# Reordered hand-over from the last state-space scan steps to expert routing, across the Vector, Scalar and Tensor engines

A Trainium2 kernel in raw Bass, reviewed for correctness before it was run.

## The reference

~~~python
import numpy as np
import jax
import jax.numpy as jnp
def _softmax(x, axis=-1):
    return jax.nn.softmax(x, axis=axis)
def _gelu(x):
    return jax.nn.gelu(x, approximate=True)
def _silu(x):
    return jax.nn.silu(x)
def _sigmoid(x):
    return jax.nn.sigmoid(x)
def _layernorm(x, axis=-1, eps=1e-05):
    m = jnp.mean(x, axis=axis, keepdims=True)
    v = jnp.var(x, axis=axis, keepdims=True)
    return (x - m) / jnp.sqrt(v + eps)
def _scatter_add(tgt, idx, src, axis=0):
    return tgt.at[idx].add(src)
def _segment_sum(src, seg, n):
    return jax.ops.segment_sum(src, seg, n)
kernel_name = 'mk_decoder_postln_d1_seqx_r8_9dc3cb'
def setup_inputs(seed: int=0):
    np.random.seed(seed)
    _w = jnp.asarray
    def _rec_inputs():
        import jax
        import jax.numpy as jnp
        _rk = jax.random.key(seed)
        x = 4.136e-05 + 0.9999 * jax.random.normal(jax.random.fold_in(_rk, 1), (4, 256, 256), jnp.float32)
        _lenS = 256 - jax.random.randint(jax.random.fold_in(_rk, 7), (4,), 0, max(1, 256 // 4) + 1, jnp.int32)
        _lenS2 = 256 - jax.random.randint(jax.random.fold_in(_rk, 8), (4,), 0, max(1, 256 // 4) + 1, jnp.int32)
        _ctx_1024P = jax.random.normal(jax.random.fold_in(_rk, 11), (4, 16, 128), jnp.float32)
        _ctx_1024c = jax.random.dirichlet(jax.random.fold_in(_rk, 511), 0.3 * jnp.ones((16,), jnp.float32), (4, 256))
        _ctx_1024t = jnp.einsum('bsk,bkd->bsd', _ctx_1024c, _ctx_1024P)
        _ctx_1024t = _ctx_1024t * jax.lax.rsqrt(jnp.mean(jnp.square(_ctx_1024t)) + 1e-12) * 0.953939
        ctx_1024 = -0.000292821 + 1.00034 * (_ctx_1024t + 0.3 * jax.random.normal(jax.random.fold_in(_rk, 611), (4, 256, 128), jnp.float32))
        return (x, ctx_1024)
    x, ctx_1024 = _rec_inputs()
    def _L0_attn_setup():
        import jax, jax.numpy as jnp
        import numpy as np
        HIDDEN = 256
        HEADS = 16
        HEAD_DIM = HIDDEN // HEADS
        key = jax.random.key(seed)
        kx, kq, kk, kv, ko = jax.random.split(key, 5)
        s = 1.0 / np.sqrt(HIDDEN)
        return {'x': jax.random.normal(kx, (2, 256, HIDDEN), dtype=jnp.float32), 'Wq': jax.random.normal(kq, (HIDDEN, HIDDEN), dtype=jnp.float32) * s, 'Wk': jax.random.normal(kk, (HIDDEN, HIDDEN), dtype=jnp.float32) * s, 'Wv': jax.random.normal(kv, (HIDDEN, HIDDEN), dtype=jnp.float32) * s, 'Wo': jax.random.normal(ko, (HIDDEN, HIDDEN), dtype=jnp.float32) * s}
    _L0_attn_all = _L0_attn_setup()
    _L0_attn_in = {k: v for k, v in _L0_attn_all.items() if k in ('Wq', 'Wk', 'Wv', 'Wo')}
    del _L0_attn_all
    def _L0_xattn_setup():
        import jax, jax.numpy as jnp
        import numpy as np
        import math
        B, L, DM = (2, 256, 128)
        DS, DC, EXP = (16, 4, 2)
        DI = EXP * DM
        DR = math.ceil(DM / 16)
        DT_MIN, DT_MAX, DT_FLOOR = (0.001, 0.1, 0.0001)
        def _ssm_forward(hidden_states, z, in_proj_w, conv_w, conv_b, x_proj_w, dt_proj_w, dt_proj_b, A_log, D):
            b = hidden_states.shape[0]
            x = jnp.einsum('ed,bld->bel', in_proj_w, hidden_states)
            xp = jnp.pad(x, ((0, 0), (0, 0), (DC - 1, 0)))
            xc = jax.lax.conv_general_dilated(xp, conv_w[:, None, :], window_strides=(1,), padding='VALID', dimension_numbers=('NCH', 'OIH', 'NCH'), feature_group_count=DI)
            u = jax.nn.silu(xc + conv_b[None, :, None])
            x_dbl = jnp.einsum('ke,bel->bkl', x_proj_w, u)
            dt_lo = x_dbl[:, :DR]
            Bm = x_dbl[:, DR:DR + DS]
            Cm = x_dbl[:, DR + DS:]
            delta = jax.nn.softplus(jnp.einsum('er,brl->bel', dt_proj_w, dt_lo) + dt_proj_b[None, :, None])
            A = -jnp.exp(A_log)
            def step(state, xs):
                d_t, B_t, C_t, u_t = xs
                dA = jnp.exp(d_t[..., None] * A)
                state = state * dA + (d_t * u_t)[..., None] * B_t[:, None, :]
                y_t = jnp.einsum('ben,bn->be', state, C_t)
                return (state, y_t)
            xs = (jnp.moveaxis(delta, -1, 0), jnp.moveaxis(Bm, -1, 0), jnp.moveaxis(Cm, -1, 0), jnp.moveaxis(u, -1, 0))
            state0 = jnp.zeros((b, DI, DS), delta.dtype)
            _, ys = jax.lax.scan(step, state0, xs)
            y = jnp.moveaxis(ys, 0, -1)
            y = y + D[None, :, None] * u
            y = y * jax.nn.silu(z)
            return jnp.swapaxes(y, 1, 2)
        key = jax.random.key(seed)
        ks = jax.random.split(key, 8)
        hidden_states = jax.random.normal(ks[0], (B, L, DM), jnp.float32)
        z = jax.random.normal(ks[1], (B, DI, L), jnp.float32)
        in_proj_w = jax.random.normal(ks[2], (DI, DM), jnp.float32) * DM ** (-0.5)
        conv_w = jax.random.normal(ks[3], (DI, DC), jnp.float32) * DC ** (-0.5)
        conv_b = jnp.zeros((DI,), jnp.float32)
        x_proj_w = jax.random.normal(ks[4], (DR + 2 * DS, DI), jnp.float32) * DI ** (-0.5)
        dt_std = DR ** (-0.5)
        dt_proj_w = jax.random.uniform(ks[5], (DI, DR), jnp.float32, -dt_std, dt_std)
        dt = jnp.exp(jax.random.uniform(ks[6], (DI,), jnp.float32) * (math.log(DT_MAX) - math.log(DT_MIN)) + math.log(DT_MIN))
        dt = jnp.clip(dt, DT_FLOOR)
        dt_proj_b = dt + jnp.log(-jnp.expm1(-dt))
        A_log = jnp.log(jnp.broadcast_to(jnp.arange(1, DS + 1, dtype=jnp.float32), (DI, DS)))
        D = jnp.ones((DI,), jnp.float32)
        return dict(hidden_states=hidden_states, z=z, in_proj_w=in_proj_w, conv_w=conv_w, conv_b=conv_b, x_proj_w=x_proj_w, dt_proj_w=dt_proj_w, dt_proj_b=dt_proj_b, A_log=A_log, D=D)
    _L0_xattn_all = _L0_xattn_setup()
    _L0_xattn_in = {k: v for k, v in _L0_xattn_all.items() if k in ('in_proj_w', 'conv_w', 'conv_b', 'x_proj_w', 'dt_proj_w', 'dt_proj_b', 'A_log', 'D')}
    del _L0_xattn_all
    def _L0_ffn_setup():
        import jax, jax.numpy as jnp
        import numpy as np
        NUM_EXPERTS = 8
        TOP_K = 2
        HIDDEN = 256
        INTER = 512
        GATE_MULT = 0.5
        DOWN_MULT = 0.25
        key = jax.random.key(seed)
        k1, k2, k3, k4, k5 = jax.random.split(key, 5)
        s_h = 1.0 / np.sqrt(HIDDEN)
        s_i = 1.0 / np.sqrt(INTER)
        return {'hidden_states': jax.random.normal(k1, (4, 256, HIDDEN), dtype=jnp.float32), 'w_router': jax.random.normal(k2, (HIDDEN, NUM_EXPERTS), dtype=jnp.float32) * s_h, 'w_gate': jax.random.normal(k3, (NUM_EXPERTS, HIDDEN, INTER), dtype=jnp.float32) * s_h, 'w_up': jax.random.normal(k4, (NUM_EXPERTS, HIDDEN, INTER), dtype=jnp.float32) * s_h, 'w_down': jax.random.normal(k5, (NUM_EXPERTS, INTER, HIDDEN), dtype=jnp.float32) * s_i}
    _L0_ffn_all = _L0_ffn_setup()
    _L0_ffn_in = {k: v for k, v in _L0_ffn_all.items() if k in ('w_router', 'w_gate', 'w_up', 'w_down')}
    del _L0_ffn_all
    return {'x': x, 'ctx_1024': ctx_1024, 'L0_attn_Wq': _L0_attn_in['Wq'], 'L0_attn_Wk': _L0_attn_in['Wk'], 'L0_attn_Wv': _L0_attn_in['Wv'], 'L0_attn_Wo': _L0_attn_in['Wo'], 'L0_xattn_in_proj_w': _L0_xattn_in['in_proj_w'], 'L0_xattn_conv_w': _L0_xattn_in['conv_w'], 'L0_xattn_conv_b': _L0_xattn_in['conv_b'], 'L0_xattn_x_proj_w': _L0_xattn_in['x_proj_w'], 'L0_xattn_dt_proj_w': _L0_xattn_in['dt_proj_w'], 'L0_xattn_dt_proj_b': _L0_xattn_in['dt_proj_b'], 'L0_xattn_A_log': _L0_xattn_in['A_log'], 'L0_xattn_D': _L0_xattn_in['D'], 'L0_ffn_w_router': _L0_ffn_in['w_router'], 'L0_ffn_w_gate': _L0_ffn_in['w_gate'], 'L0_ffn_w_up': _L0_ffn_in['w_up'], 'L0_ffn_w_down': _L0_ffn_in['w_down']}
def reference(x, ctx_1024, L0_attn_Wq, L0_attn_Wk, L0_attn_Wv, L0_attn_Wo, L0_xattn_in_proj_w, L0_xattn_conv_w, L0_xattn_conv_b, L0_xattn_x_proj_w, L0_xattn_dt_proj_w, L0_xattn_dt_proj_b, L0_xattn_A_log, L0_xattn_D, L0_ffn_w_router, L0_ffn_w_gate, L0_ffn_w_up, L0_ffn_w_down):
    import jax
    import jax.numpy as jnp
    def _L0_attn_ref(x, Wq, Wk, Wv, Wo):
        import jax, jax.numpy as jnp
        import numpy as np
        HIDDEN = 256
        HEADS = 16
        HEAD_DIM = HIDDEN // HEADS
        b, s, _ = x.shape
        def split_heads(t):
            return t.reshape(b, s, HEADS, HEAD_DIM).transpose(0, 2, 1, 3)
        Q = split_heads(x @ Wq.T)
        K = split_heads(x @ Wk.T)
        V = split_heads(x @ Wv.T)
        scores = jnp.einsum('bhqd,bhkd->bhqk', Q, K) / jnp.sqrt(jnp.float32(HEAD_DIM))
        causal = jnp.tril(jnp.ones((s, s), dtype=bool))
        scores = jnp.where(causal, scores, jnp.float32(-jnp.inf))
        attn = jax.nn.softmax(scores, axis=-1)
        out = jnp.einsum('bhqk,bhkd->bhqd', attn, V)
        out = out.transpose(0, 2, 1, 3).reshape(b, s, HIDDEN)
        return out @ Wo.T
    def _L0_xattn_ref(hidden_states, z, in_proj_w, conv_w, conv_b, x_proj_w, dt_proj_w, dt_proj_b, A_log, D):
        import jax, jax.numpy as jnp
        import numpy as np
        import math
        B, L, DM = (2, 256, 128)
        DS, DC, EXP = (16, 4, 2)
        DI = EXP * DM
        DR = math.ceil(DM / 16)
        DT_MIN, DT_MAX, DT_FLOOR = (0.001, 0.1, 0.0001)
        def _ssm_forward(hidden_states, z, in_proj_w, conv_w, conv_b, x_proj_w, dt_proj_w, dt_proj_b, A_log, D):
            b = hidden_states.shape[0]
            x = jnp.einsum('ed,bld->bel', in_proj_w, hidden_states)
            xp = jnp.pad(x, ((0, 0), (0, 0), (DC - 1, 0)))
            xc = jax.lax.conv_general_dilated(xp, conv_w[:, None, :], window_strides=(1,), padding='VALID', dimension_numbers=('NCH', 'OIH', 'NCH'), feature_group_count=DI)
            u = jax.nn.silu(xc + conv_b[None, :, None])
            x_dbl = jnp.einsum('ke,bel->bkl', x_proj_w, u)
            dt_lo = x_dbl[:, :DR]
            Bm = x_dbl[:, DR:DR + DS]
            Cm = x_dbl[:, DR + DS:]
            delta = jax.nn.softplus(jnp.einsum('er,brl->bel', dt_proj_w, dt_lo) + dt_proj_b[None, :, None])
            A = -jnp.exp(A_log)
            def step(state, xs):
                d_t, B_t, C_t, u_t = xs
                dA = jnp.exp(d_t[..., None] * A)
                state = state * dA + (d_t * u_t)[..., None] * B_t[:, None, :]
                y_t = jnp.einsum('ben,bn->be', state, C_t)
                return (state, y_t)
            xs = (jnp.moveaxis(delta, -1, 0), jnp.moveaxis(Bm, -1, 0), jnp.moveaxis(Cm, -1, 0), jnp.moveaxis(u, -1, 0))
            state0 = jnp.zeros((b, DI, DS), delta.dtype)
            _, ys = jax.lax.scan(step, state0, xs)
            y = jnp.moveaxis(ys, 0, -1)
            y = y + D[None, :, None] * u
            y = y * jax.nn.silu(z)
            return jnp.swapaxes(y, 1, 2)
        return _ssm_forward(hidden_states, z, in_proj_w, conv_w, conv_b, x_proj_w, dt_proj_w, dt_proj_b, A_log, D)
    def _L0_ffn_ref(hidden_states, w_router, w_gate, w_up, w_down):
        import jax, jax.numpy as jnp
        import numpy as np
        NUM_EXPERTS = 8
        TOP_K = 2
        HIDDEN = 256
        INTER = 512
        GATE_MULT = 0.5
        DOWN_MULT = 0.25
        orig_shape = hidden_states.shape
        x = hidden_states.reshape(-1, orig_shape[-1])
        router_logits = x @ w_router
        probs = jax.nn.softmax(router_logits, axis=-1)
        top_vals, top_idx = jax.lax.top_k(probs, TOP_K)
        out = jnp.zeros_like(x)
        for e in range(NUM_EXPERTS):
            w_e = jnp.sum(jnp.where(top_idx == e, top_vals, 0.0), axis=-1)
            g = x @ w_gate[e] * GATE_MULT
            u = x @ w_up[e]
            h = jax.nn.silu(g) * u @ w_down[e] * DOWN_MULT
            out = out + w_e[:, None] * h
        return out.reshape(orig_shape)
    x = _layernorm(x + _L0_attn_ref(x, L0_attn_Wq, L0_attn_Wk, L0_attn_Wv, L0_attn_Wo), axis=-1)
    x = _layernorm(x + _L0_xattn_ref(ctx_1024, x, L0_xattn_in_proj_w, L0_xattn_conv_w, L0_xattn_conv_b, L0_xattn_x_proj_w, L0_xattn_dt_proj_w, L0_xattn_dt_proj_b, L0_xattn_A_log, L0_xattn_D), axis=-1)
    x = _layernorm(x + _L0_ffn_ref(x, L0_ffn_w_router, L0_ffn_w_gate, L0_ffn_w_up, L0_ffn_w_down), axis=-1)
    return x
_drawn_inputs = setup_inputs
def setup_inputs(seed=0):
    import zlib
    import numpy as np
    out = dict(_drawn_inputs(seed))
    spreads = {'L0_xattn_conv_b': (0.0, 0.1), 'L0_xattn_D': (1.0, 0.2)}
    factors = {'L0_xattn_dt_proj_w': 6.418, 'L0_xattn_dt_proj_b': 2.69}
    for name, (base, spread) in spreads.items():
        noise = np.random.default_rng([zlib.crc32(name.encode()), seed]).standard_normal(out[name].shape)
        drawn = base * np.exp(spread * noise) if base else spread * noise
        out[name] = jnp.asarray(drawn.astype(out[name].dtype))
    for name, factor in factors.items():
        out[name] = (out[name] * factor).astype(out[name].dtype)
    return out
~~~

## The kernel before

This version passed the check below.

Parts that the change does not touch are left out, as marked.

~~~python
from contextlib import ExitStack
import concourse.bass as bass
from concourse import mybir
F32 = mybir.dt.float32
F32R = mybir.dt.float32r
BF16 = mybir.dt.bfloat16
U32 = mybir.dt.uint32
I32 = mybir.dt.int32
ALU = mybir.AluOpType
ACT = mybir.ActivationFunctionType
AX_X = mybir.AxisListType.X
P = 128
LN_EPS = 1e-5
MASKED = -1e38
GATE_MULT = 0.5
DOWN_MULT = 0.25
BANK = 512
class Chain:
    def __init__(self, engine, semaphore):
        self.engine, self.semaphore, self.base, self.n = engine, semaphore, 0, 0
    def at(self, base):
        self.base, self.n = base, 0
# ... lines 23 to 56 left out
):
    B, S, HID = x.shape
    DM = ctx_in.shape[2]
    DI, DC = conv_w.shape
    DS = A_log.shape[1]
    DR = dt_proj_w.shape[1]
    NE, _, INTER = w_gate.shape
    HEADS = 16
    HD = HID // HEADS
    QC = S // P
    FC = HID // P
    NT = B * QC
    T = B * S
    HALVES = DI // P
    IC = INTER // P
    SCORE = P + S
    SCALE = float(HD) ** -0.5
    BC = 2 * DS
    NP = DS // 2
    STEPS = B * NP
    TH = T // BANK
    BH = B // TH
    GROUPS = 4
    GH = HEADS // GROUPS
    TOPK = 2
    PICKS = TOPK * NT
    SLOTS = TOPK * T // P + NE - 1
    EXPERT = 3 * FC * INTER
    EARLY = 5
    KNOWN = NT - QC
    SPARE = SLOTS * P
    DA, ST, CR, PR = 3, 5, 4, 8
    assert DM == P and DI == S == HID and QC == FC == HALVES == 2 and HD == 16 and BC == 32 and TH == 2
    with ExitStack() as stack:
        def sb(name, shape, dt=F32):
            return stack.enter_context(nc.sbuf_tensor(name, shape, dt))
        def sem(name):
            return stack.enter_context(nc.semaphore(name))
        def wide(view):
            return view.rearrange("p (o n) -> p o n", o=1)
        x2_rows = nc.dram_tensor("x2_rows", [T, HID], F32)
        z_out = nc.dram_tensor("z_out", [SPARE + TOPK * T, HID], F32)
        c_dram = nc.dram_tensor("c_dram", [DS, T], F32)
# ... lines 100 to 182 left out
        XG, YG = 3, 3
# ... lines 184 to 223 left out
        psS = stack.enter_context(nc.psum_tensor("psS", [P, 4, BANK], F32))
        psD = stack.enter_context(nc.psum_tensor("psD", [P, 2, BANK], F32))
        psB, psY = psD[:, 0, :], psD[:, 1, :]
        psT = stack.enter_context(nc.psum_tensor("psT", [P, BANK], F32))
        psO = stack.enter_context(nc.psum_tensor("psO", [P, BANK], F32))
# ... lines 229 to 293 left out
        def _(sp):
# ... lines 295 to 318 left out
            def load_c(g):
                b, m = divmod(g, NP)
                if g >= CR:
                    sp.wait_ge(hC_rdy, g - CR + 1)
                rows = c_dram[2 * m:2 * m + 2, b * S:(b + 1) * S].rearrange("(o n) s -> o n s", o=1)
                sp.dma_start(c_rows[:, g % CR], rows.broadcast_to([P, 2, S])).then_inc(ld_c[g % CR], 16)
            def load_expert(e):
                for i, w in enumerate((w_gate, w_up)):
# ... lines 327 to 338 left out
            for b in range(B):
# ... lines 340 to 349 left out
                if b + 2 < B:
                    load_x(b + 2)
            sp.wait_ge(scanned, 2 * STEPS)
            load_expert(EARLY)
            sp.wait_ge(attn_ps, B)
            sp.wait_ge(y_sum, sums(STEPS - 2))
            load_expert(NE - 1)
            sp.wait_ge(y_sum, sums(STEPS))
            for e in range(EARLY + 1, NE - 1):
                load_expert(e)
# ... lines 360 to 374 left out
        def _(pool):
# ... lines 376 to 415 left out
            def inverse_deviation(k, n, done, count):
# ... lines 417 to 421 left out
                link(pool.tensor_tensor(rstd[:, n], rstd[:, n], exponent[:], ALU.pow))
                pool.tensor_tensor(shift[:, n], shift[:, n], rstd[:, n], ALU.mult).then_inc(rstd_rdy, 1)
            def inverse_deviation_only(k, n):
                pool.wait_ge(var_rdy, k + 1)
                link(pool.tensor_scalar(rstd[:, n], mv[:, n, :, 1], LN_EPS, None, ALU.add))
                pool.tensor_tensor(rstd[:, n], rstd[:, n], exponent[:], ALU.pow).then_inc(rstd_rdy, 1)
            def multiply_c(g):
                pool.wait_ge(ld_c[g % CR], 16 * (g // CR + 1))
                pool.wait_ge(scanned, 2 * g + 2)
                pool.tensor_tensor(states[:, g % ST], states[:, g % ST], c_rows[:, g % CR].rearrange(
                    "p n (o s) -> p n o s", o=1).broadcast_to([P, 2, HALVES, S]), ALU.mult).then_inc(hC_rdy, 1)
                pool.wait_ge(hC_rdy, g + 1)
                b, m = divmod(g, NP)
                if m == NP - 1:
# ... lines 436 to 443 left out
                else:
                    pool.wait_ge(y_sum, sums(g))
                pool.tensor_tensor(y_sb[:, b % 2], y_sb[:, b % 2], states[:, g % ST, 0], ALU.add).then_inc(y_sum, 1)
            def gate_output(b):
                pool.wait_ge(folded, b + 1)
                pool.wait_ge(gx_rdy, b + 1)
                pool.tensor_tensor(y_sb[:, b % 2], y_sb[:, b % 2], gx[:, b % 2], ALU.mult).then_inc(gated_rdy, 1)
            link(pool.memset(exponent[:], -0.5))
            for b in range(B):
# ... lines 453 to 479 left out
            pool.tensor_tensor(marks[:, 1], in_slot, iota_row[:, SLOTS:SLOTS + PICKS].rearrange(
                "p (k o) -> p k o", o=1).broadcast_to([P, PICKS, SLOTS]), ALU.mult).then_inc(marks_pool, 1)
            def gather(s):
                if s >= XG:
# ... lines 484 to 507 left out
        def _(act):
# ... lines 509 to 581 left out
            def decay(g):
                b, m = divmod(g, NP)
                if g >= DA:
                    act.wait_ge(scanned, 2 * (g - DA) + 2)
                else:
                    act.wait_ge(zeroed, 1 + DA)
# ... lines 588 to 607 left out
            def exponentials(G, r):
                H = GH * G + r
# ... lines 610 to 615 left out
            def take_probT(G, j):
                act.wait_ge(probT_ps, 3 * G + j + 1)
                if G > 0:
                    act.wait_ge(pv_ps, G)
                act.copy(probT[:, j], psT[:].rearrange("p (h n) -> p h n", h=GH)).then_inc(psT_taken, 1)
            def take_o(G):
                act.wait_ge(pv_ps, G + 1)
                act.copy(oT_sb[:], psO[:, 0:S]).then_inc(o_rdy, 1)
            def take_oT(b):
                act.wait_ge(oT_ps, b + 1)
                act.copy(hT, two(psT[:])).then_inc(psT_taken, 1)
            def normalise_rows(k, src, n, done, count):
                act.wait_ge(rstd_rdy, k + 1)
                for q in range(QC):
                    ins = act.activation(src(q), src(q), ACT.Identity, bias=shift[:, n, q:q + 1], scale=rstd[:, n, q:q + 1])
                ins.then_inc(done, count)
            def x1_of(b):
                return lambda q: x1[:, b % 2, q]
            def tiles(t):
                return lambda q: x_sb[:, 2 * t + q]
            def half_tanh(b):
                act.wait_ge(x1_rdy, b + 1)
                act.activation(gx[:, b % 2], x1[:, b % 2], ACT.Tanh, scale=0.5).then_inc(tanh_rdy, 1)
            def take_x2T(b):
                act.wait_ge(x2T_ps, b + 1)
                act.copy(x2T[:], two(psT[:])).then_inc(psT_taken, 1)
            act.wait_ge(du_rdy, 1)
            decay(0)
            for b in range(B):
                f = b - 1
                for m in range(NP):
# ... lines 647 to 651 left out
                    G = GROUPS * b + m
# ... lines 653 to 664 left out
                    if m == 0 and f >= 0:
                        normalise_rows(2 * f, x1_of(f), 0, x1_rdy, 1)
                        half_tanh(f)
                    elif m == 4:
                        if f >= 0:
                            normalise_rows(2 * f + 1, tiles(f), 1, x2_rdy, 1)
                        if b + 1 < B:
                            take_xT(b + 1)
                        if b < B - 1:
                            skip(b + 1)
                    elif m == 5 and f >= 0:
                        take_x2T(f)
                    elif m == 6:
                        if b + 1 < B:
                            take_q(b + 1)
                        take_oT(b)
                    elif m == 7 and b + 1 < B:
                        take_k(b + 1)
                        take_v(b + 1)
            normalise_rows(2 * (B - 1), x1_of(B - 1), 0, x1_rdy, 1)
            half_tanh(B - 1)
            def shifted_exponentials(part, lo, hi):
                act.wait_ge(shifted, part + 1)
                act.activation(probs[:, lo:hi], probs[:, lo:hi], ACT.Exp).then_inc(lexp_rdy, 1)
            shifted_exponentials(0, 0, KNOWN)
            take_x2T(B - 1)
            shifted_exponentials(1, KNOWN, NT)
            act.wait_ge(in_slot_rdy, 1)
            act.activation(marks[:, 0], in_slot, ACT.Identity, scale=iota_col[:]).then_inc(marks_act, 1)
            def take_rows(s):
                act.wait_ge(xgT_ps, s + 1)
                if s >= 2:
                    act.wait_ge(up_ps, s - 1)
                act.copy(xgT[:, s % 2], psT[:, 0:FC * P].rearrange("p (k n) -> p k n", k=FC)).then_inc(xgT_rdy, 1)
            def gate(s):
                act.wait_ge(gate_ps, s + 1)
                if s >= 2:
                    act.wait_ge(h_rdy, s - 1)
                act.activation(silu_g[:, s % 2], psS[:, s % 2, :], ACT.Silu, scale=GATE_MULT).then_inc(silu_rdy, 1)
            def take_y(s):
                act.wait_ge(down_ps, s + 1)
                if s >= YG:
                    act.wait_ge(z_stored[s % YG], 16 * (s // YG))
                act.copy(y_rows[:, s % YG], y_bank(s)).then_inc(y_rdy, 1)
# ... lines 709 to 726 left out
            def final_norm(t):
                n = t % 2
                act.wait_ge(rstd_rdy, 2 * B + t + 1)
                if t < NT // QC - 1:
                    act.activation(x_sb[:, 2 * t], x_sb[:, 2 * t], ACT.Identity, bias=shift[:, n, 0:1], scale=rstd[:, n, 0:1])
# ... lines 732 to 736 left out
        def _(dve):
# ... lines 738 to 744 left out
            link(dve.tensor_reduce(hmask[:], hsum[:].rearrange("p (g a) -> p a g", a=2), AX_X, ALU.add))
            dve.tensor_scalar(hmask[:], hmask[:], SCALE, None, ALU.mult).then_inc(pick_rdy, 1)
            dve.wait_ge(winT_ps, 1)
            dve.tensor_copy(winT, psO[:, 0:DI]).then_inc(winT_rdy, 1)
# ... lines 749 to 768 left out
            def take_bc(th):
# ... lines 770 to 772 left out
                dve.tensor_copy(bc_parts[:, cols], bank).then_inc(bc_hi_rdy, 1)
                dve.tensor_scalar(bc_half[0:BC, cols], bank[0:BC, :], 0.5, None, ALU.mult).then_inc(half_rdy, 1)
                dve.wait_ge(bc_hi_rdy, th + 1)
                dve.tensor_tensor(bc_r[0:3 * BC, cols], bank, bc_parts[:, cols], ALU.subtract).then_inc(bc_rest_rdy, 1)
# ... lines 777 to 786 left out
            def finish_delta(b):
                dve.wait_ge(fixed_rdy, b + 1)
                dve.wait_ge(log_rdy, b // BH + 1)
                link(dve.tensor_tensor(delta[:, b], delta[:, b], of_batch(e_log, b), ALU.add))
                dve.tensor_tensor(du[:, b], delta[:, b], u_sb[:, b], ALU.mult).then_inc(du_rdy, 1)
            def take_first_q():
                dve.wait_ge(q_ps, 1)
                for a in range(2):
                    dve.tensor_scalar(q_m[:, a], two(psO[:]), hmask[:, a:a + 1], None, ALU.mult).then_inc(q_rdy, 1)
            def take_first_k():
                dve.wait_ge(k_ps, 1)
# ... lines 798 to 809 left out
            dve.wait_ge(ld_small, 16 * 3)
            dve.tensor_scalar(vec_sb[:, 1, :], vec_sb[:, 1, :], 0.5, None, ALU.mult).then_inc(D_rdy, 1)
            take_bc(0)
            positive_part(0)
# ... lines 814 to 821 left out
            def multiply_b(g):
# ... lines 823 to 825 left out
                for n in range(2):
                    dve.wait_ge(b_ps, 2 * g + n + 1)
                    dve.tensor_tensor(halves(psD[:, n, :]), du[:, b], halves(psD[:, n, :]), ALU.mult).then_inc(b_used, 1)
            def scan(g):
                if g >= ST:
                    if by_tensor(g - ST):
                        dve.wait_ge(last_ps, g // NP)
                    else:
                        dve.wait_ge(y_sum, sums(g - ST + 1))
                for n in range(2):
                    dve.wait_ge(b_used, 2 * g + n + 1)
                    dve.wait_ge(dA_rdy, 4 * g + 2 * n + 2)
                    dve.tensor_tensor_scan(
                        states[:, g % ST, n].rearrange("p h s -> p (h s)"), dA[:, g % DA, n].rearrange("p h s -> p (h s)"),
                        psD[:, n, :], 0.0, ALU.mult, ALU.add).then_inc(scanned, 1)
            def maxima(G):
                dve.wait_ge(score_ps, G + 1)
                dve.tensor_reduce(negmax[:, G % 2, 0], psS[:, :, 0:P], AX_X, ALU.max, negate=True)
                dve.tensor_reduce(negmax[:, G % 2, 1], psS[:, :, P:SCORE], AX_X, ALU.max, negate=True).then_inc(max_rdy, 1)
            def normalise(G):
# ... lines 846 to 849 left out
                dve.tensor_tensor(
                    o_sb[:, :, t * P:(t + 1) * P].rearrange("p q (r a d) -> p q r a d", a=2, d=HD)[:, :, :, a],
                    back[:, :, :, 0:HD], recip[:].rearrange("p q (r o) -> p q r o", o=1).broadcast_to([P, QC, GH, HD]),
                    ALU.mult).then_inc(norm_rdy, 1)
            def norm_stats(k, src, n=0):
                if k >= 2:
                    dve.wait_ge(rstd_rdy, k - 1)
                for q in range(QC):
                    dve.bn_stats(stats[:, q], src(q))
# ... lines 859 to 861 left out
                ins.then_inc(var_rdy, 1)
            def x1_of(b):
                return lambda q: x1[:, b % 2, q]
            def tiles(t):
                return lambda q: x_sb[:, 2 * t + q]
            def residual(b):
                dve.wait_ge(attn_ps, b + 1)
                dve.tensor_tensor(x1[:, b % 2], two(psS[:, 0, :]), x_in[:, b % 2], ALU.add).then_inc(res_rdy, 1)
                dve.wait_ge(res_rdy, b + 1)
                norm_stats(2 * b, x1_of(b), 0)
            def gating(b):
                dve.wait_ge(tanh_rdy, b + 1)
                dve.scalar_tensor_tensor(out=gx[:, b % 2], in0=gx[:, b % 2], scalar=1.0, in1=x1[:, b % 2],
                                         op0=ALU.add, op1=ALU.mult).then_inc(gx_rdy, 1)
            def fold_last(b):
                dve.wait_ge(y_sum, sums(NP * (b + 1)))
                dve.wait_ge(last_ps, b + 1)
                dve.tensor_tensor(y_sb[:, b % 2], y_sb[:, b % 2], halves(psO[:]), ALU.add).then_inc(folded, 1)
            def gate_output(b):
                dve.wait_ge(y_sum, sums(NP * (b + 1)))
                dve.wait_ge(gx_rdy, b + 1)
                dve.tensor_tensor(y_sb[:, b % 2], y_sb[:, b % 2], gx[:, b % 2], ALU.mult).then_inc(gated_rdy, 1)
            def add_gated(b):
                dve.wait_ge(gatedT_ps, b + 1)
                dve.tensor_tensor(x_sb[:, 2 * b:2 * b + 2], two(psT[:]), x1[:, b % 2], ALU.add).then_inc(psT_taken, 1)
                dve.wait_ge(psT_taken, taken["gated", b])
                norm_stats(2 * b + 1, tiles(b), 1)
            def take_logits(b):
                dve.wait_ge(logit_ps, b + 1)
                dve.tensor_copy(logits[:, 2 * b:2 * b + QC, :],
                                psT[:, 0:QC * NE].rearrange("p (t e) -> p t e", t=QC)).then_inc(psT_taken, 1)
            for b in range(B):
                f = b - 1
                for m in range(NP):
                    g = NP * b + m
                    multiply_b(g)
                    if g == 0:
                        maxima(0)
                    scan(g)
                    if m == 3 and f >= 0:
                        add_gated(f)
                    if 0 < m < GROUPS or g > 0 and m == 0:
                        maxima(GROUPS * b + m)
                    if 0 < g < B:
                        finish_delta(g)
                    if 2 <= m <= 5:
                        normalise(GROUPS * b + m - 2)
                    if m == 1 and f >= 0:
                        fold_last(f)
                        gating(f)
                    elif m == 6:
                        if f >= 0:
                            take_logits(f)
                    elif m == 7:
                        residual(b)
            def per_expert(view):
                return view.rearrange("p (t o) -> p t o", o=1).broadcast_to([P, view.shape[1], NE])
            def add_last_state():
                g, b = STEPS - 1, B - 1
                dve.wait_ge(scanned, 2 * STEPS)
                dve.wait_ge(ld_c[g % CR], 16 * (g // CR + 1))
                link(dve.tensor_tensor(states[:, g % ST], states[:, g % ST], c_rows[:, g % CR].rearrange(
                    "p n (o s) -> p n o s", o=1).broadcast_to([P, 2, HALVES, S]), ALU.mult))
                link(dve.tensor_tensor(states[:, g % ST, 0], states[:, g % ST, 0], states[:, g % ST, 1], ALU.add))
                dve.wait_ge(y_sum, sums(g))
                dve.tensor_tensor(y_sb[:, b % 2], y_sb[:, b % 2], states[:, g % ST, 0], ALU.add).then_inc(y_sum, 1)
            def shift_logits(lo, hi):
                link(dve.tensor_reduce(small[:, 0, lo:hi], logits[:, lo:hi], AX_X, ALU.max))
                dve.tensor_tensor(probs[:, lo:hi], logits[:, lo:hi], per_expert(small[:, 0, lo:hi]),
                                  ALU.subtract).then_inc(shifted, 1)
            def largest(part, lo, hi):
                dve.wait_ge(lexp_rdy, part + 1)
                link(dve.tensor_reduce(small[:, 1, lo:hi], probs[:, lo:hi], AX_X, ALU.add))
                link(dve.reciprocal(small[:, 2, lo:hi], small[:, 1, lo:hi]))
                link(dve.scalar_tensor_tensor(out=probs[:, lo:hi], in0=probs[:, lo:hi], scalar=DOWN_MULT,
                                              in1=per_expert(small[:, 2, lo:hi]), op0=ALU.mult, op1=ALU.mult))
                for t in range(lo, hi):
                    dve.max(top_val[:, t], probs[:, t])
                dve.drain()
            def pick_experts(lo, hi):
                n = hi - lo
                for t in range(lo, hi):
                    dve.max_index(top_idx[:, t], top_val[:, t], probs[:, t])
                dve.drain()
                link(dve.tensor_copy(top_idx_f[:, lo:hi], top_idx[:, lo:hi]))
                link(dve.tensor_tensor(
                    picked[:, :, lo:hi],
                    iota8[:].rearrange("p (o q e) -> p o q e", o=1, q=1).broadcast_to([P, TOPK, n, NE]),
                    top_idx_f[:, lo:hi, 0:TOPK].rearrange("p t (i o) -> p i t o", o=1).broadcast_to([P, TOPK, n, NE]),
                    ALU.is_equal))
                dve.tensor_tensor(picks_b[:, lo:hi], picked[:, 0, lo:hi], picked[:, 1, lo:hi], ALU.add).then_inc(picks_rdy, 1)
            def by_pick(view, lo, hi):
                return view.rearrange("p (i t) -> p i t", i=TOPK)[:, :, lo:hi]
            def take_ranks(part, lo, hi):
                dve.wait_ge(rank_ps, part + 1)
                ranks = psB[:, lo * NE:hi * NE].rearrange("p (o t e) -> p o t e", o=1, e=NE)
                link(dve.tensor_tensor(picked_rank[:, :, lo:hi], picked[:, :, lo:hi],
                                       ranks.broadcast_to([P, TOPK, hi - lo, NE]), ALU.mult))
                link(dve.tensor_reduce(by_pick(rank, lo, hi), picked_rank[:, :, lo:hi], AX_X, ALU.add))
            def tiles_and_places(lo, hi):
                n = hi - lo
                passed = over.rearrange("p (i t) k -> p i t k", i=TOPK)[:, :, lo:hi]
                link(dve.tensor_tensor(passed, by_pick(rank, lo, hi).rearrange("p i (t o) -> p i t o", o=1).broadcast_to(
                    [P, TOPK, n, NE - 1]), steps128[:, 1:].rearrange("p (i o k) -> p i o k", i=1, o=1).broadcast_to(
                        [P, TOPK, n, NE - 1]), ALU.is_ge))
                link(dve.tensor_reduce(by_pick(tile_of, lo, hi), passed, AX_X, ALU.add))
                return dve.scalar_tensor_tensor(out=by_pick(place, lo, hi), in0=by_pick(tile_of, lo, hi), scalar=-float(P),
                                                in1=by_pick(rank, lo, hi), op0=ALU.mult, op1=ALU.add)
            def mark_places(i, lo, hi):
                dve.tensor_tensor(
                    in_tile[:, i * NT + lo:i * NT + hi],
                    iota_row[:].rearrange("p (o n) -> p o n", o=1).broadcast_to([P, hi - lo, P]),
                    place[:, i * NT + lo:i * NT + hi].rearrange("p (k o) -> p k o", o=1).broadcast_to([P, hi - lo, P]),
                    ALU.is_equal).then_inc(in_tile_rdy, 1)
            def place_rows():
# ... lines 977 to 987 left out
                link(dve.tensor_tensor(slot, base_of, tile_of, ALU.add))
                dve.tensor_tensor(in_slot, iota_row[:, 0:SLOTS].rearrange("p (o s) -> p o s", o=1).broadcast_to(
                    [P, PICKS, SLOTS]), slot.rearrange("p (k o) -> p k o", o=1).broadcast_to([P, PICKS, SLOTS]),
                    ALU.is_equal).then_inc(in_slot_rdy, 1)
                mark_places(1, 0, KNOWN)
                for i in range(TOPK):
                    mark_places(i, KNOWN, NT)
                link(dve.tensor_tensor(reached, iota_row[:, 0:SLOTS].rearrange("p (s o) -> p s o", o=1).broadcast_to(
                    [P, SLOTS, NE]), ends.rearrange("p (o e) -> p o e", o=1).broadcast_to([P, SLOTS, NE]), ALU.is_ge))
                link(dve.tensor_reduce(slot_e, reached, AX_X, ALU.add))
                dve.tensor_scalar(slot_expert[:], slot_e, float(NE - 1), None, ALU.min).then_inc(slots_rdy, 1)
                dve.wait_ge(rows_ps, 1)
                found = psY[:, 0:2 * SLOTS].rearrange("p (l s) -> p l s", l=2)
                link(dve.tensor_copy(row_f, found[:, 0]))
                link(dve.scalar_tensor_tensor(out=row_f, in0=found[:, 1], scalar=float(P), in1=row_f, op0=ALU.mult,
                                              op1=ALU.add))
                link(dve.tensor_scalar(plane, row_f, float(SPARE + T), -float(T), ALU.is_ge, ALU.mult))
                link(dve.tensor_tensor(plane, plane, row_f, ALU.add))
                dve.tensor_scalar(row_in[:], plane, -float(SPARE), 0.0, ALU.add, ALU.max).then_inc(rows_rdy, 1)
                dve.tensor_tensor(row_out[:], row_f, spare_rows[:], ALU.max).then_inc(rows_rdy, 1)
            def apply_last_norm():
                dve.wait_ge(rstd_rdy, 2 * B)
                for q in range(QC):
                    at = 2 * (B - 1) + q
                    ins = dve.tensor_scalar(x_sb[:, at], x_sb[:, at], mv[:, 1, q, 0:1], rstd[:, 1, q:q + 1],
                                            ALU.subtract, ALU.mult)
                ins.then_inc(x2_rdy, 1)
            add_last_state()
            dve.wait_ge(psT_taken, taken["logit", B - 2])
            dve.wait_ge(consts_b, 1)
            link(dve.memset(picks_b, 0.0))
            shift_logits(0, KNOWN)
            gating(B - 1)
            gate_output(B - 1)
            add_gated(B - 1)
            largest(0, 0, KNOWN)
            apply_last_norm()
            pick_experts(0, KNOWN)
            take_logits(B - 1)
            dve.wait_ge(psT_taken, taken["logit", B - 1])
            shift_logits(KNOWN, NT)
            take_ranks(0, 0, KNOWN)
            largest(1, KNOWN, NT)
            pick_experts(KNOWN, NT)
            link(tiles_and_places(0, KNOWN))
            mark_places(0, 0, KNOWN)
            def take_hidden(s):
                dve.wait_ge(hgT_ps, s + 1)
                if s >= 2:
                    dve.wait_ge(down_ps, s - 1)
                dve.tensor_copy(hgT[:, s % 2], psB.rearrange("p (c n) -> p c n", c=IC)).then_inc(hgT_rdy, 1)
            def hidden(s):
                dve.wait_ge(silu_rdy, s + 1)
                dve.wait_ge(up_ps, s + 1)
                if s >= 2:
                    dve.wait_ge(hgT_ps, s - 1)
                dve.tensor_tensor(h_f[:, s % 2], silu_g[:, s % 2], psS[:, 2 + s % 2, :], ALU.mult).then_inc(h_rdy, 1)
            place_rows()
            for s in range(SLOTS):
                if s > 0:
                    take_hidden(s - 1)
                hidden(s)
            take_hidden(SLOTS - 1)
            def combine(t):
                at = 2 * t
                dve.wait_ge(ld_z[t], 32)
                for i in range(TOPK):
                    link(dve.scalar_tensor_tensor(out=x_sb[:, at], in0=z_rows[i][:, at], scalar=top_val[:, at, i:i + 1],
                                                  in1=x_sb[:, at], op0=ALU.mult, op1=ALU.add))
                dve.wait_ge(z_sum, t + 1)
                norm_stats(2 * B + t, lambda q: psS[:, t, 0:HID] if q else x_sb[:, at], t % 2)
            for t in range(NT // QC):
                combine(t)
            n, at = (NT // QC - 1) % 2, NT - QC
            dve.wait_ge(rstd_rdy, 2 * B + NT // QC)
            dve.tensor_scalar(x_sb[:, at], x_sb[:, at], mv[:, n, 0, 0:1], rstd[:, n, 0:1], ALU.subtract,
                              ALU.mult).then_inc(last_rdy, 1)
        @block.tensor
        def _(pe):
# ... lines 1067 to 1145 left out
            def broadcast_b(g, n):
# ... lines 1147 to 1149 left out
                if g > 0:
                    pe.wait_ge(scanned, 2 * (g - 1) + n + 1)
                pe.matmul(halves(psD[:, n, :]), pick(2 * m + n), wide(bc_parts[:, b * S:(b + 1) * S]).broadcast_to(
                    [3 * BC, HALVES, S]), start=True, stop=True).then_inc(b_ps, 1)
# ... lines 1154 to 1180 left out
            def take_turn(use):
                if taken[use] > 1:
                    pe.wait_ge(psT_taken, taken[use] - 1)
            def transpose_probs(G, j):
                if j == 0:
# ... lines 1186 to 1190 left out
            def weigh_values(G):
# ... lines 1192 to 1195 left out
                for k in range(QC):
                    pe.wait_ge(psT_taken, taken["prob", 3 * G + 1 + k])
                    for r in range(GH):
                        out_ps = psO[32 * r:32 * r + BC, k * P:S].rearrange("p (j n) -> p j n", n=P)
# ... lines 1200 to 1202 left out
            def add_last(b):
                g = NP * (b + 1) - 1
                pe.wait_ge(hC_rdy, g + 1)
                pe.wait_ge(norm_rdy, GROUPS * (b + 1))
                for n in range(2):
# ... lines 1208 to 1221 left out
            def project_out(b):
                pe.wait_ge(psT_taken, taken["oT", b])
                if b + 1 < B:
                    pe.wait_ge(xT_rdy, b + 2)
# ... lines 1226 to 1240 left out
            def transpose_x2(b):
# ... lines 1242 to 1247 left out
                ins.then_inc(x2T_ps, 1)
            def route(b):
                take_turn(("logit", b))
                for q in range(QC):
# ... lines 1252 to 1254 left out
                ins.then_inc(logit_ps, 1)
            def keep_warm(n, bank=psS[:, 3, :]):
                for _ in range(n):
                    pe.matmul(bank.rearrange("p (k n) -> p k n", n=P), ident_b[:],
# ... lines 1259 to 1290 left out
            for b in range(B):
                f = b - 1
                for m in range(NP):
                    g = NP * b + m
                    G = GROUPS * b + m
# ... lines 1296 to 1327 left out
                    elif m == 5:
# ... lines 1329 to 1333 left out
                        if not more:
                            keep_warm(6)
                        if more:
                            project_qk(b + 1, 0, 0, psS[:, 1, :], q_ps)
# ... lines 1338 to 1341 left out
                    elif m == 6:
                        if more:
                            project_qk(b + 1, 1, 0, psS[:, 2, :], k_ps)
                        if f >= 0:
                            route(f)
                        if not more:
                            broadcast_b(g + 1, 0)
                            broadcast_b(g + 1, 1)
                        transpose_o(b)
                        if not more:
                            keep_warm(2)
                        if more:
                            broadcast_b(g + 1, 0)
                            broadcast_b(g + 1, 1)
                            project_qk(b + 1, 1, 1, psS[:, 2, :], k_ps)
                        project_out(b)
                    elif m == 7 and more:
                        project_v(b + 1, 0, psS[:, 3, :])
                        broadcast_b(g + 1, 0)
                        broadcast_b(g + 1, 1)
                        project_v(b + 1, 1, psS[:, 3, :])
            keep_warm(16)
            transpose_gated(B - 1)
            keep_warm(14)
            transpose_x2(B - 1)
            keep_warm(2)
            pe.wait_ge(psT_taken, taken["x2T", B - 1])
            route(B - 1)
            def carry(out_ps, t):
                return pe.matmul(out_ps[:, t + 1:], ones_b[:], picks_b[:, t:t + 1].broadcast_to([P, NT - t, NE]),
                                 start=False, stop=True, skip_group_check=True)
            def rank_picks(part, lo, hi):
                pe.wait_ge(picks_rdy, part + 1)
                out_ps = psB[:, 0:(NT + 1) * NE].rearrange("p (t e) -> p t e", e=NE)
                if part == 0:
                    pe.wait_ge(scanned, 2 * STEPS)
                    pe.matmul(out_ps, lower[:], picks_b, start=True, stop=True)
                else:
                    pe.matmul(out_ps[:, lo:hi], lower[:], picks_b[:, lo:hi], start=False, stop=True, skip_group_check=True)
                for t in range(lo, hi):
                    ins = carry(out_ps, t)
                ins.then_inc(rank_ps, 1)
            def invert_places():
                pe.wait_ge(marks_act, 1)
                pe.wait_ge(marks_pool, 1)
                known = list(range(KNOWN))
                late = list(range(KNOWN, NT))
                order = known + [NT + t for t in known] + late + [NT + t for t in late]
                done = [1] * KNOWN + [2] * KNOWN + [3] * len(late) + [4] * len(late)
                for n, k in enumerate(order):
                    if n == 0 or done[n] > done[n - 1]:
                        pe.wait_ge(in_tile_rdy, done[n])
                    ins = pe.matmul(psY[:, 0:2 * SLOTS], in_tile[:, k], marks[:, :, k], start=(n == 0),
                                    stop=(n == PICKS - 1))
                ins.then_inc(rows_ps, 1)
            def expert_of(s):
                return pe.value_load(slot_expert[0:1, s:s + 1], min_val=0, max_val=NE - 1)
            def transpose_rows(s):
                pe.wait_ge(gathered[s % XG], 16 * (s // XG + 1))
                if s > 0:
                    pe.wait_ge(xgT_rdy, s)
# ... lines 1403 to 1407 left out
                    ins = pe.matmul(psS[:, bank, :], xgT[:, s % 2, k, :], gate_up_of(bass.ds(e, 1), i)[:, k, :],
                                    start=(k == 0), stop=(k == FC - 1))
                ins.then_inc(done, 1)
            def transpose_hidden(s):
                pe.wait_ge(h_rdy, s + 1)
                if s > 0:
                    pe.wait_ge(hgT_rdy, s)
                for c in range(IC):
                    ins = pe.transpose(psB[:, c * P:(c + 1) * P], h_f[:, s % 2, c * P:(c + 1) * P], ident[:])
                ins.then_inc(hgT_ps, 1)
            def down(s, e):
                pe.wait_ge(hgT_rdy, s + 1)
                if s >= 2:
                    pe.wait_ge(y_rdy, s - 1)
                for c in range(IC):
                    ins = pe.matmul(y_bank(s), hgT[:, s % 2, c, :], down_of(bass.ds(e, 1))[:, c, :], start=(c == 0),
                                    stop=(c == IC - 1))
                ins.then_inc(down_ps, 1)
            rank_picks(0, 0, KNOWN)
            keep_warm(10)
            rank_picks(1, KNOWN, NT)
            keep_warm(14)
            invert_places()
            keep_warm(14)
            pe.wait_ge(slots_rdy, 1)
            pe.wait_ge(ld_expert, 48 * NE)
            e_before, e = None, expert_of(0)
            transpose_rows(0)
            for s in range(SLOTS):
                pe.wait_ge(xgT_rdy, s + 1)
                if s >= 2:
                    pe.wait_ge(silu_rdy, s - 1)
                project(s, e, 0, s % 2, gate_ps)
                if s > 0:
                    transpose_hidden(s - 1)
                if s + 1 < SLOTS:
                    transpose_rows(s + 1)
# ... lines 1445 to 1463 left out
_INS = ['x', 'ctx_1024', 'L0_attn_Wq', 'L0_attn_Wk', 'L0_attn_Wv', 'L0_attn_Wo', 'L0_xattn_in_proj_w',
        'L0_xattn_conv_w', 'L0_xattn_conv_b', 'L0_xattn_x_proj_w', 'L0_xattn_dt_proj_w', 'L0_xattn_dt_proj_b',
        'L0_xattn_A_log', 'L0_xattn_D', 'L0_ffn_w_router', 'L0_ffn_w_gate', 'L0_ffn_w_up', 'L0_ffn_w_down']
_OUTS = [((4, 256, 256), 'float32')]
def kernel(**inputs):
# ... lines 1469 to 1474 left out
    for name in _INS:
        a = _np.ascontiguousarray(inputs[name])
        arrays[f"in_{name}_dram"] = a
        args.append(nc.dram_tensor(f"in_{name}_dram", a.shape, _mybir.dt.from_np(a.dtype), kind="ExternalInput").ap())
    for i, (shape, dtype) in enumerate(_OUTS):
        dt = _mybir.dt.from_np(_np.dtype(dtype))
        args.append(nc.dram_tensor(f"out_{i}_dram", shape, dt, kind="ExternalOutput").ap())
# ... lines 1482 to 1486 left out
~~~

## The change

The change shortens the serial tail after the last scan step. The multiply of the last state by its C rows moves into the scan loop, ahead of the last attention residual. The softmax, top-2 search, ranks and places of the six token tiles whose logits are already known are pulled into the gaps while the last batch's gating, normalisation and transposes are under way. `pick_experts` is split into `find_picks` and `mark_picks` so that the index search can fill those gaps. The Scalar and Tensor streams are reordered to match, with warm-up matmuls retuned.

~~~diff
--- before.py
+++ after.py
@@ -680,14 +680,14 @@
                         take_oT(b)
                     elif m == 7 and b + 1 < B:
                         take_k(b + 1)
                         take_v(b + 1)
-            normalise_rows(2 * (B - 1), x1_of(B - 1), 0, x1_rdy, 1)
-            half_tanh(B - 1)
             def shifted_exponentials(part, lo, hi):
                 act.wait_ge(shifted, part + 1)
                 act.activation(probs[:, lo:hi], probs[:, lo:hi], ACT.Exp).then_inc(lexp_rdy, 1)
             shifted_exponentials(0, 0, KNOWN)
+            normalise_rows(2 * (B - 1), x1_of(B - 1), 0, x1_rdy, 1)
+            half_tanh(B - 1)
             take_x2T(B - 1)
             shifted_exponentials(1, KNOWN, NT)
             act.wait_ge(in_slot_rdy, 1)
             act.activation(marks[:, 0], in_slot, ACT.Identity, scale=iota_col[:]).then_inc(marks_act, 1)
@@ -889,8 +889,15 @@
             def take_logits(b):
                 dve.wait_ge(logit_ps, b + 1)
                 dve.tensor_copy(logits[:, 2 * b:2 * b + QC, :],
                                 psT[:, 0:QC * NE].rearrange("p (t e) -> p t e", t=QC)).then_inc(psT_taken, 1)
+            def multiply_last():
+                g = STEPS - 1
+                dve.wait_ge(scanned, 2 * STEPS)
+                dve.wait_ge(ld_c[g % CR], 16 * (g // CR + 1))
+                dve.tensor_tensor(states[:, g % ST], states[:, g % ST], c_rows[:, g % CR].rearrange(
+                    "p n (o s) -> p n o s", o=1).broadcast_to([P, 2, HALVES, S]), ALU.mult).then_inc(hC_rdy, 1)
+                dve.wait_ge(hC_rdy, STEPS)
             for b in range(B):
                 f = b - 1
                 for m in range(NP):
                     g = NP * b + m
@@ -912,17 +919,16 @@
                     elif m == 6:
                         if f >= 0:
                             take_logits(f)
                     elif m == 7:
+                        if b == B - 1:
+                            multiply_last()
                         residual(b)
             def per_expert(view):
                 return view.rearrange("p (t o) -> p t o", o=1).broadcast_to([P, view.shape[1], NE])
             def add_last_state():
                 g, b = STEPS - 1, B - 1
-                dve.wait_ge(scanned, 2 * STEPS)
-                dve.wait_ge(ld_c[g % CR], 16 * (g // CR + 1))
-                link(dve.tensor_tensor(states[:, g % ST], states[:, g % ST], c_rows[:, g % CR].rearrange(
-                    "p n (o s) -> p n o s", o=1).broadcast_to([P, 2, HALVES, S]), ALU.mult))
+                dve.wait_ge(rstd_rdy, 2 * b + 1)
                 link(dve.tensor_tensor(states[:, g % ST, 0], states[:, g % ST, 0], states[:, g % ST, 1], ALU.add))
                 dve.wait_ge(y_sum, sums(g))
                 dve.tensor_tensor(y_sb[:, b % 2], y_sb[:, b % 2], states[:, g % ST, 0], ALU.add).then_inc(y_sum, 1)
             def shift_logits(lo, hi):
@@ -937,12 +943,13 @@
                                               in1=per_expert(small[:, 2, lo:hi]), op0=ALU.mult, op1=ALU.mult))
                 for t in range(lo, hi):
                     dve.max(top_val[:, t], probs[:, t])
                 dve.drain()
-            def pick_experts(lo, hi):
-                n = hi - lo
+            def find_picks(lo, hi):
                 for t in range(lo, hi):
                     dve.max_index(top_idx[:, t], top_val[:, t], probs[:, t])
+            def mark_picks(lo, hi):
+                n = hi - lo
                 dve.drain()
                 link(dve.tensor_copy(top_idx_f[:, lo:hi], top_idx[:, lo:hi]))
                 link(dve.tensor_tensor(
                     picked[:, :, lo:hi],
@@ -1011,27 +1018,30 @@
                     at = 2 * (B - 1) + q
                     ins = dve.tensor_scalar(x_sb[:, at], x_sb[:, at], mv[:, 1, q, 0:1], rstd[:, 1, q:q + 1],
                                             ALU.subtract, ALU.mult)
                 ins.then_inc(x2_rdy, 1)
-            add_last_state()
             dve.wait_ge(psT_taken, taken["logit", B - 2])
             dve.wait_ge(consts_b, 1)
             link(dve.memset(picks_b, 0.0))
             shift_logits(0, KNOWN)
+            largest(0, 0, KNOWN)
+            add_last_state()
             gating(B - 1)
             gate_output(B - 1)
+            find_picks(0, QC)
             add_gated(B - 1)
-            largest(0, 0, KNOWN)
+            find_picks(QC, KNOWN)
+            mark_picks(0, KNOWN)
             apply_last_norm()
-            pick_experts(0, KNOWN)
+            take_ranks(0, 0, KNOWN)
+            link(tiles_and_places(0, KNOWN))
+            mark_places(0, 0, KNOWN)
             take_logits(B - 1)
             dve.wait_ge(psT_taken, taken["logit", B - 1])
             shift_logits(KNOWN, NT)
-            take_ranks(0, 0, KNOWN)
             largest(1, KNOWN, NT)
-            pick_experts(KNOWN, NT)
-            link(tiles_and_places(0, KNOWN))
-            mark_places(0, 0, KNOWN)
+            find_picks(KNOWN, NT)
+            mark_picks(KNOWN, NT)
             def take_hidden(s):
                 dve.wait_ge(hgT_ps, s + 1)
                 if s >= 2:
                     dve.wait_ge(down_ps, s - 1)
@@ -1359,15 +1369,8 @@
                         project_v(b + 1, 0, psS[:, 3, :])
                         broadcast_b(g + 1, 0)
                         broadcast_b(g + 1, 1)
                         project_v(b + 1, 1, psS[:, 3, :])
-            keep_warm(16)
-            transpose_gated(B - 1)
-            keep_warm(14)
-            transpose_x2(B - 1)
-            keep_warm(2)
-            pe.wait_ge(psT_taken, taken["x2T", B - 1])
-            route(B - 1)
             def carry(out_ps, t):
                 return pe.matmul(out_ps[:, t + 1:], ones_b[:], picks_b[:, t:t + 1].broadcast_to([P, NT - t, NE]),
                                  start=False, stop=True, skip_group_check=True)
             def rank_picks(part, lo, hi):
@@ -1380,8 +1383,17 @@
                     pe.matmul(out_ps[:, lo:hi], lower[:], picks_b[:, lo:hi], start=False, stop=True, skip_group_check=True)
                 for t in range(lo, hi):
                     ins = carry(out_ps, t)
                 ins.then_inc(rank_ps, 1)
+            keep_warm(32)
+            transpose_gated(B - 1)
+            keep_warm(10)
+            rank_picks(0, 0, KNOWN)
+            keep_warm(2)
+            transpose_x2(B - 1)
+            keep_warm(2)
+            pe.wait_ge(psT_taken, taken["x2T", B - 1])
+            route(B - 1)
             def invert_places():
                 pe.wait_ge(marks_act, 1)
                 pe.wait_ge(marks_pool, 1)
                 known = list(range(KNOWN))
@@ -1422,9 +1434,8 @@
                 for c in range(IC):
                     ins = pe.matmul(y_bank(s), hgT[:, s % 2, c, :], down_of(bass.ds(e, 1))[:, c, :], start=(c == 0),
                                     stop=(c == IC - 1))
                 ins.then_inc(down_ps, 1)
-            rank_picks(0, 0, KNOWN)
             keep_warm(10)
             rank_picks(1, KNOWN, NT)
             keep_warm(14)
             invert_places()
~~~

## The check

The check is the build for the chip, then a run in the instruction-level simulator with its race detector on. The run must end, and the outputs must be finite and agree with the reference within bounds. The ways it can end:

A. it passes
B. a data race: two accesses to the same memory (SBUF, PSUM or DRAM) that nothing orders, a PSUM bank conflict among them
C. a semaphore race: a wait that different increments can meet, or an increment or clear that is not ordered with a wait and can change what the wait sees
D. deadlock or hang: instructions wait on each other for ever, whether the build finds the cycle, the simulator stops, or the run times out
E. NaN or inf turns up in an output or on the way
F. wrong values: finite, but they differ from the reference by more than the check allows
G. a read of memory that was never written or still holds another tile's data, or an access out of bounds
H. the build refuses the kernel: no space, an operand or instruction that the hardware rules do not allow, or a check of the builder such as low-precision accumulation
I. the chip stops the program with an error

## The review, before the run

Constants: B=4, NP=8, STEPS=32, CR=4, ST=5, NT=8, KNOWN=6.

**hC_rdy (highest risk).** Before the change only Pool raised this semaphore, once per `multiply_c(g)` for g=0..30. The last step was multiplied on DVE inside `add_last_state` under `link`, with no `hC_rdy` increment. Now `multiply_last` adds a DVE increment, `.then_inc(hC_rdy, 1)`. Pool still counts on exact values after each multiply: `pool.wait_ge(hC_rdy, g + 1)`.

What orders the DVE increment after Pool's increments?
- `dve.wait_ge(scanned, 2 * STEPS)` concerns DVE's own scans.
- `dve.wait_ge(ld_c[g % CR], 16 * (g // CR + 1))` waits for 128 on `ld_c[3]`. SP issued that load after `hC_rdy >= 31 - 4 + 1 = 28`, so it proves only `multiply_c(27)`.
- `scan(31)` waits `y_sum >= sums(27)`, which covers Pool only up to step 26.
- The PE and ACT paths into `scan(31)` give `b_ps` and `dA_rdy`. No visible line there waits for Pool's multiply of step 30.

So Pool may still be in step 28, 29 or 30 when DVE increments. With Pool's increments 0..29 done, the count is 30. DVE's increment makes it 31, and Pool's `wait_ge(hC_rdy, 31)` passes while `multiply_c(30)` is still writing `states[:, 0]`. Pool's following add then reads that slot. The same holds for the waits of 29 and 30.

`dve.wait_ge(hC_rdy, STEPS)` needs all 32, so DVE is safe, but it comes after the increment and protects nothing on Pool. Even if Pool happens to be ahead in the simulated timing, no edge says so.

The other visible semaphores that two engines raise are ordered. `y_sum` has `dve.wait_ge(y_sum, sums(g))` before DVE's increment. `psT_taken` goes by PE turns. `marks_act` and `marks_pool` are kept apart.

**Other hC_rdy waits.** `load_c` needs at most 28, already reached. PE's `add_last` for batches 0..2 needs at most 24. Both are safe.

**Deadlock.**
- DVE blocks in `multiply_last` until Pool ends step 30, which needs only `scanned >= 62`, C rows and earlier sums. This holds unless Pool's hidden order puts the last `inverse_deviation` before `multiply_c(30)`, which is unlikely.
- ACT now runs `shifted_exponentials(0, ...)` before normalising x1. DVE emits `shifted` before it waits for `rstd_rdy >= 7` or `tanh_rdy >= 4`, so there is no cycle.
- PE runs `transpose_gated`, `rank_picks(0)`, `transpose_x2`, `route`. DVE runs `add_gated`, `mark_picks`, `apply_last_norm`, `take_ranks(0)`, `take_logits`. Each wait of one of these two streams on the other is fed by an earlier item of the other stream.

**PSUM.** `rank_picks(0)` uses psB after `scanned >= 64`. Transposes and routing use psT, and warm-up uses `psS[:, 3, :]`, so nothing clears psB's accumulation bits between parts 0 and 1. DVE's part-0 read precedes its second `picks_rdy`, for which PE's part 1 waits. psT turns keep the order gated, x2T, logit.

**DVE read-after-write.** The Trainium skill's page "VectorE: DVE Perf Modes" says consecutive DVE operations need a semaphore for this. The split multiply and add have the `hC_rdy >= 32` wait, and `largest` ends in `drain()` before `find_picks`. `mark_picks` drains before reading `top_idx`. These are safe.

**Counts and values.** `in_tile_rdy` keeps its order 1 to 4, `picks_rdy` stays at 2 and `var_rdy` keeps its order. `picks_b` is still zeroed before rank matmuls read it. Arithmetic and shapes are unchanged.

**Aliases.** The memset of `picks_b` and `mark_places(0, ...)` now run earlier. Their backing memory is not shown, which leaves a small data-race risk.

Least trust: the DVE increment of `hC_rdy` in `multiply_last`.

A 0.26, B 0.08, C 0.56, D 0.05, E 0.01, F 0.02, G 0.01, H 0.01, I 0.00

Forecast: C.

## The result

The version failed with a semaphore race.

~~~text
SemaphoreRace: DVE (I-2409) increments semaphore 146:hC_rdy from 31 to 32 and is not ordered after Pool (I-554)'s wait for it >= 29, which can be met by Pool (I-552) (incremented it to 29) and also by this update: on hardware the wait may pass after either.
~~~

## The repair

A later version passed the same check. Against the failing version:

~~~diff
--- before.py
+++ after.py
@@ -888,21 +888,20 @@
                 norm_stats(2 * b + 1, tiles(b), 1)
             def take_logits(b):
                 dve.wait_ge(logit_ps, b + 1)
                 dve.tensor_copy(logits[:, 2 * b:2 * b + QC, :],
                                 psT[:, 0:QC * NE].rearrange("p (t e) -> p t e", t=QC)).then_inc(psT_taken, 1)
             def multiply_last():
                 g = STEPS - 1
                 dve.wait_ge(scanned, 2 * STEPS)
                 dve.wait_ge(ld_c[g % CR], 16 * (g // CR + 1))
-                dve.tensor_tensor(states[:, g % ST], states[:, g % ST], c_rows[:, g % CR].rearrange(
-                    "p n (o s) -> p n o s", o=1).broadcast_to([P, 2, HALVES, S]), ALU.mult).then_inc(hC_rdy, 1)
-                dve.wait_ge(hC_rdy, STEPS)
+                link(dve.tensor_tensor(states[:, g % ST], states[:, g % ST], c_rows[:, g % CR].rearrange(
+                    "p n (o s) -> p n o s", o=1).broadcast_to([P, 2, HALVES, S]), ALU.mult))
             for b in range(B):
                 f = b - 1
                 for m in range(NP):
                     g = NP * b + m
                     multiply_b(g)
                     if g == 0:
                         maxima(0)
                     scan(g)
                     if m == 3 and f >= 0:
~~~

## Why

`hC_rdy` counts finished multiplies of a state by its C rows. In the version before the change, the visible code raised it only in Pool's `multiply_c(g)`. Pool also waits on the exact count right after each multiply, with `pool.wait_ge(hC_rdy, g + 1)`.

The change moved the multiply of the last step (g = 31), which already ran on the Vector engine in `add_last_state`, into `multiply_last` and ended it with `.then_inc(hC_rdy, 1)`. The semaphore now had two engines raising it. A wait on a count cannot tell which engine supplied an increment.

What orders the new increment against Pool's? In program order, two waits stand directly before it:
- `dve.wait_ge(scanned, 2 * STEPS)` counts the Vector engine's own scans.
- `dve.wait_ge(ld_c[g % CR], 16 * (g // CR + 1))` is, for g = 31, a wait for 128 on `ld_c[3]`. `load_c(31)` was issued after `sp.wait_ge(hC_rdy, g - CR + 1)`, which is 28.

So the Vector engine is known to come after the increment to 28, which is `multiply_c(27)`, and after nothing later that is visible. The wait inside `scan(31)` reaches back only to step 26.

With the count at 28, a Vector increment makes it 29. Pool's wait for 29, the one in `multiply_c(28)`, can then pass before Pool's own increment. That is the wait the tool names: it can be met by Pool's I-552, which raised the semaphore to 29, and also by the Vector update. By the same arithmetic the waits for 30 and 31 are open as well. A wait for 28 is not, because the count is already 28 before the Vector engine may act.

In the simulated run the Vector update went "from 31 to 32", so Pool had already made all its increments. The checker objected to a missing order, not to wrong data in that run.

`dve.wait_ge(hC_rdy, STEPS)` does not help. It stands after the increment and holds back only the Vector engine.

The repair removes both lines that tie the Vector engine to `hC_rdy`. It wraps the multiply in `link(...)` instead, as the old `add_last_state` did with the same instruction. In the visible code Pool is again the only engine that raises `hC_rdy`, so each of its waits can be met only by its own increments. This cures the fault and does not merely silence the check.

The total of 32 is no longer reached, and no visible call still needs it: `load_c` asks for at most 28 and Pool's own waits for at most 31. `add_last(b)` would ask for 32 only with b = 3, and its calls are left out. The old version, with 31 increments, passed too. The order between the multiply and the add in `add_last_state` no longer passes through `hC_rdy`: `link`, whose body is left out, now stands in its place, and the add still stands behind `dve.wait_ge(rstd_rdy, 2 * b + 1)`. The order on `y_sb` still rests on `dve.wait_ge(y_sum, sums(g))`, which was not touched.

The repair leaves every other move of the change in place: the early multiply, the split of `pick_experts`, the new Scalar order and the new Tensor order. The later version passed, so none of those was a fault for this check.

Waiting for `hC_rdy` to reach 31 before the Vector multiply might also have closed the race. That was not run.

## On a chip

Harm on a chip is possible but not shown: Pool's wait could pass while its multiply is still running, and the following Pool add reads that slot. Both are elementwise on the same partitions, and the Trainium skill's "GPSIMD Engine Reference" reports stale reads only where a different core wrote the partitions, each core finishing its share of one instruction before starting the next. This rests on that page and the visible code, and no chip run is shown.

## The review in hindsight

The review named the cause and chose the right letter. The deciding step was to ask what the Vector increment comes after, and to reduce the `ld_c[3]` wait to `hC_rdy >= 28`, which it said "proves only `multiply_c(27)`". It also saw that `dve.wait_ge(hC_rdy, STEPS)` comes too late to protect Pool.

It worked its example at the wait for 31 and added that "the same holds for the waits of 29 and 30". The tool names 29, which is the first open wait by the review's own bound of 28. Its remark that Pool might be ahead in simulated timing fits the tool's "from 31 to 32".

Its sentence "Pool's following add then reads that slot" is true of the code and makes no claim about data on a chip. The review left open whether that read could be stale there, which the section above takes up.

## What to carry to other kernels

When an instruction gains a completion increment, check whether that increment joins a semaphore that another engine raises and also waits on at exact counts. Find the highest count that provably precedes the new increment; every wait above it that other increments were meant to satisfy may be open to the new one and has to be checked. A wait placed after the increment does not repair this. If only the engine that runs the instruction needs the order, consider keeping it off the shared count, as the passing version does with `link`, and check that no wait still needs the larger total.
